# Gated attention from a context, then shared and top-2 routed experts

A Trainium2 kernel in raw Bass, and a series of changes to it. Each change is traced through the code, then its result is given.

Each of four batches is normalised, mixed by an attention matrix built from the projected context, added back under a tanh gate, and normalised again. Matrix products split each fp32 operand into a high and a low part and add three TensorE matmuls in PSUM; ScalarE, or a DMA for the expert weights, writes the high part, and VectorE or GpSimd subtracts it to get the low part. The shared expert's steps are woven into the attention stages and into the top-2 routing that VectorE computes after them, token rows are scattered by expert into `xs_dram`, and 39 row tiles pass through the routed experts while GpSimd refills a three-slot ring of split weights through `raw`. The five engine programs run in parallel, and explicit semaphores order them and their DMAs.

## The inputs

The reference program's inputs, by name, type and shape:

~~~text
x: float32 [4, 512, 512]
ctx_1024: float32 [4, 512, 256]
g_xattn: float32 [1]
g_ffn: float32 [1]
L0_xattn_Wq: float32 [128, 256]
L0_xattn_bq: float32 [128]
L0_xattn_Wk: float32 [128, 256]
L0_xattn_bk: float32 [128]
L0_ffn_gate_w: float32 [8, 512]
L0_ffn_router_bias: float32 [8]
L0_ffn_W1: float32 [8, 512, 352]
L0_ffn_W3: float32 [8, 512, 352]
L0_ffn_W2: float32 [8, 352, 512]
L0_ffn_sw1: float32 [704, 512]
L0_ffn_sw3: float32 [704, 512]
L0_ffn_sw2: float32 [512, 704]
~~~

## The kernel

This version passes the check below. Parts that the changes do not touch are left out, as marked.

~~~python
from contextlib import ExitStack
import concourse.bass as bass
from concourse import mybir
P = 128
B, L, D = 4, 512, 512
C, DQ = 256, 128
E, F = 8, 352
KC = D // P
CC = C // P
TB = L // P
TT = B * TB
FCH = [128, 128, 96]
W13, W2C = KC * 2 * F, len(FCH) * D
WC = W13 + W2C
PIECES = [(0, W13 // 2), (W13 // 2, W13 // 2), (W13, W2C)]
PARTS = 8
PART = 2 * WC // PARTS
RAW = 3 * W2C
RING = 3
RT = (2 * TT * P + E * (P - 1)) // P
EPS = 1e-5
ORDER = """N0 N1 Q0 Q1 U0 L0 L1 X0 E0 U1 V0 E1 D0 X1 N2 D1 A0 W0 L2 U2 V1 E2 A1 X2 N3 D2 W1 L3 E3 U3 V2 A2 D3
# ... lines 23 to 26 left out
ALU = mybir.AluOpType
ACT = mybir.ActivationFunctionType
AX = mybir.AxisListType.X
def flamingo_kernel(nc, x, ctxT, wqk, bqk, gwT, rbias, gates, wall, out, xn_dram, xs_dram, ys_dram):
    x_t = x.rearrange("b (t p) d -> p b t d", p=P)
    out_t = out.rearrange("b (t p) d -> (b t) p d", p=P)
    xn_t = xn_dram.rearrange("(t p) d -> t p d", p=P)
    xs_t = xs_dram.rearrange("(t p) d -> t p d", p=P)
    ys_t = ys_dram.rearrange("(t p) d -> t p d", p=P)
    with ExitStack() as es:
        def sem(name):
            return es.enter_context(nc.semaphore(name))
        place = {"at": (nc.sbuf_base + 31) // 32 * 32}
        def sb(name, shape, dt, at=None):
            n = 4
            for s in shape[1:]:
                n *= s
            off = place["at"] if at is None else at
            t = nc.alloc_sbuf_tensor_at(name, shape, dt, offset=off)
            if at is None:
                place["at"] += (n + 31) // 32 * 32
            return t
# ... lines 49 to 116 left out
        xT_h = sb("xT_h", [P, KC, P], F32R)
        xT_l = sb("xT_l", [P, KC, P], F32R)
        xd_at = place["at"]
        xd = sb("xd", [P, 4, D], F32)
        score = sb("score", [P, TT, E], F32)
        sel = sb("sel", [P, TT, E], F32)
        top8 = sb("top8", [P, TT, 8], F32)
        idx8 = sb("idx8", [P, TT, 8], U32)
        idxf = sb("idxf", [P, TT, 2], F32)
        one_hot = [sb(f"one_hot{k}", [P, TT, E], F32) for k in range(2)]
        mask = sb("mask", [P, TT * E], F32R)
        ones = sb("ones", [P, P], F32R)
        tmp = sb("tmp", [P, TT, E], F32)
        cnt = sb("cnt", [P, TT, E], F32)
        pre = [sb(f"pre{k}", [P, TT, E], F32) for k in range(2)]
        picked = sb("picked", [P, 2, TT], F32)
        wsum = sb("wsum", [P, TT], F32)
        weight = sb("weight", [P, 2, TT], F32)
        ntile = sb("ntile", [P, E], F32)
        first = sb("first", [P, E], F32)
        first_r = sb("first_r", [P, E], F32)
        slot_f = sb("slot_f", [P, TT], F32)
        slot = sb("slot", [P, 2, TT], U32)
        passed = sb("passed", [P, RT + 1, E - 1], F32)
        tile_f = sb("tile_f", [P, 2, RT + 1], F32)
        tile_tab = sb("tile_tab", [P, 2, RT + 1], I32)
        free_tab = sb("free_tab", [P, E], I32)
        assert place["at"] <= 229376, place["at"]
        place["at"] = xd_at
        ysb = sb("ysb", [P, 2, D], F32)
        bank = [es.enter_context(nc.psum_tensor(f"bank{i}", [P, 512], F32)) for i in range(8)]
        s_const = sem("s_const")
        s_pool_c = sem("s_pool_c")
        s_zero = sem("s_zero")
        s_fill = sem("s_fill")
        s_wqk_h, s_wqk_l = sem("s_wqk_h"), sem("s_wqk_l")
        s_tanh = sem("s_tanh")
        s_x, s_ctx = sem("s_x"), sem("s_ctx")
        s_ctx_h, s_ctx_l = sem("s_ctx_h"), sem("s_ctx_l")
        s_q_ps, s_q_h, s_q_l = sem("s_q_ps"), sem("s_q_h"), sem("s_q_l")
        s_bn1, s_rstd1, s_lnx = sem("s_bn1"), sem("s_rstd1"), sem("s_lnx")
        s_lx_ps, s_lx_h, s_lx_l = sem("s_lx_ps"), sem("s_lx_h"), sem("s_lx_l")
        s_e_ps, s_max, s_exp, s_rsum, s_att = (sem(f"s_{n}") for n in ("e_ps", "max", "exp", "rsum", "att"))
        s_at_ps, s_at_h, s_at_l = sem("s_at_ps"), sem("s_at_h"), sem("s_at_l")
        s_xm_ps, s_x1 = sem("s_xm_ps"), sem("s_x1")
        s_bn2, s_rstd2, s_xn = sem("s_bn2"), sem("s_rstd2"), sem("s_xn")
        s_xn_st = [sem(f"s_xn_st{k}") for k in range(2)]
        s_xt_ps, s_xt_h, s_xt_l = sem("s_xt_ps"), sem("s_xt_h"), sem("s_xt_l")
        s_lg_ps, s_lg = sem("s_lg_ps"), sem("s_lg")
        s_dve, s_pool = sem("s_dve"), sem("s_pool")
        s_score = sem("s_score")
        s_mask, s_rank_ps, s_route, s_slot = sem("s_mask"), sem("s_rank_ps"), sem("s_route"), sem("s_slot")
        s_xd = [sem(f"s_xd{k}") for k in range(4)]
        s_sc = [sem(f"s_sc{k}") for k in range(4)]
        s_wraw = [sem(f"s_wraw{k}") for k in range(3)]
        s_whi = [sem(f"s_whi{k}") for k in range(3)]
        s_wlo, s_shared = sem("s_wlo"), sem("s_shared")
        s_xs = [sem(f"s_xs{k}") for k in range(2)]
        s_xT_ps, s_xT_h, s_xT_l = sem("s_xT_ps"), sem("s_xT_h"), sem("s_xT_l")
        s_h1, s_h3, s_silu, s_g = sem("s_h1"), sem("s_h3"), sem("s_silu"), sem("s_g")
        s_th = sem("s_th")
        s_gT_ps, s_gT_h, s_gT_l = sem("s_gT_ps"), sem("s_gT_h"), sem("s_gT_l")
        s_y, s_yacc, s_ycp = sem("s_y"), sem("s_yacc"), sem("s_ycp")
        s_yst = [sem(f"s_yst{k}") for k in range(2)]
        s_gy = [sem(f"s_gy{k}") for k in range(8)]
        s_comb = sem("s_comb")
        s_out = sem("s_out")
        b_h1, b_h3, b_gT, b_y, b_xT = bank[0], bank[1], bank[2], bank[3:5], bank[5]
        b_of = {n: bank[4 + k] for k, names in enumerate((
            "Q0 E0 E2 A2 M2 T2", "Q1 E1 A1 A3 M3 T3", "L0 A0 L3 M0 T0 G", "L1 L2 E3 M1 T1")) for n in names.split()}
        b_rank = bank[6:8]
        f = lambda ap: ap.bitcast(F32)
        def wait_alone(eng, semaphore, value):
            value = eng.to_reg(value)
            eng.wait_ge(s_pool_c, 2)
            eng.wait_ge(semaphore, value)
        block = es.enter_context(nc.Block())
        @block.sync
        def _(sp):
            ctx_t = ctxT.rearrange("b (c p) l -> p b c l", p=P)
            def load_ctx(b):
                dst = ctx_f[:, :].rearrange("p (o c l) -> p o c l", o=1, c=CC)
                sp.dma_start(dst, ctx_t[:, bass.ds(b, 1)]).then_inc(s_ctx, 16)
            def load_x(b):
                dst = acc[:, b * TB * D:(b + 1) * TB * D].rearrange("p (t d) -> p t d", t=TB)
                sp.dma_start(dst, x_t[:, b]).then_inc(s_x, 16)
            for k in range(2):
                sp.sem_inc(s_xn_st[k], 16)
            load_ctx(0)
            sp.dma_start(wqk_f.rearrange("p (c n) -> p c n", c=CC), wqk.rearrange("(c p) n -> p c n", p=P)).then_inc(s_const, 16)
            load_x(0)
            sp.dma_start(bias_qk[:, :], bqk).then_inc(s_const, 16)
            sp.dma_start(gw_f[:, :].rearrange("p (c n) -> p c n", c=KC), gwT.rearrange("(c p) n -> p c n", p=P)).then_inc(s_const, 16)
            sp.dma_start(rb[:, :], rbias).then_inc(s_const, 16)
            sp.dma_start(gate_in[:, :], gates).then_inc(s_const, 16)
            for b in range(1, B):
                sp.wait_ge(s_x, 16 * b)
                load_x(b)
            def attention_io(b, more):
                if more:
                    sp.wait_ge(s_ctx_l, b + 1)
                    load_ctx(b + 1)
                for t in range(TB):
                    sp.wait_ge(s_xn, b * TB + (t + 1))
                    sp.dma_start(xn_t[bass.ds(b * TB + t, 1)].rearrange("o p d -> p o d"),
                                 rows[:, t % 2:t % 2 + 1, :]).then_inc(s_xn_st[t % 2], 16)
            attention_io(0, True)
            sp.wait_ge(s_zero, 1)
            sp.dma_start(xs_dram.rearrange("(t p) d -> p t d", p=P),
                         zero[:, :].rearrange("p (o d) -> p o d", o=1).broadcast_to([P, RT, D])).then_inc(s_fill, 16)
            with sp.Fori(1, B - 1) as b:
                attention_io(b, True)
            attention_io(B - 1, False)
            def load_xs(t, k):
                sp.dma_start(xs[:, k:k + 1, :], xs_t[bass.ds(t, 1)].rearrange("o p d -> p o d")).then_inc(s_xs[k], 16)
            sp.wait_ge(s_xm_ps, TT)
            for k in range(2):
                sp.wait_ge(s_xn_st[k], 16 + 16 * TT // 2)
            for t in range(TT):
                k = t % 4
                if t >= 4:
                    sp.wait_ge(s_sc[k], 32 * (t // 4))
                sp.dma_start(xd[:, k, :], xn_t[t]).then_inc(s_xd[k], 16)
            for k in range(4):
                sp.wait_ge(s_sc[k], 2 * 16 * TT // 4)
            for t in range(4):
                if t >= 2:
                    sp.wait_ge(s_xT_ps, t - 1)
                load_xs(t, t % 2)
            def store_y(t, k):
                sp.wait_ge(s_ycp, t + 3)
                sp.dma_start(ys_t[bass.ds(t, 1)].rearrange("o p d -> p o d"), ysb[:, k:k + 1, :]).then_inc(s_yst[k], 16)
            with sp.Fori(0, (RT - 5) // 2) as j:
                for k in range(2):
                    sp.wait_ge(s_xT_ps, j * 2 + (k + 3))
                    load_xs(j * 2 + (k + 4), k)
                    store_y(j * 2 + k, k)
            for t in range((RT - 5) // 2 * 2, RT):
                if t + 4 < RT:
                    sp.wait_ge(s_xT_ps, t + 3)
                    load_xs(t + 4, t % 2)
                store_y(t, t % 2)
            for t in range(TT):
                sp.wait_ge(s_comb, t + 1)
                sp.dma_start(out_t[t], acc[:, t * D:(t + 1) * D]).then_inc(s_out, 16)
            sp.wait_ge(s_out, 16 * TT)
        @block.gpsimd
        def _(pool):
            gp = nc.gpsimd
            for k in range(2):
                pool.sem_inc(s_yst[k], 16)
            gp.memset(ident[:, :], 0.0).then_inc(s_pool_c, 1)
            gp.memset(zero[:, :], 0.0).then_inc(s_zero, 1)
            pool.wait_ge(s_pool_c, 1)
            gp.affine_select(out=ident[:, :], in_=ident[:, :], compare_op=ALU.not_equal, fill=1.0,
                             base=0, pattern=[[-1, P]], channel_multiplier=1).then_inc(s_pool_c, 1)
            gp.memset(neg_half[:, :], -0.5).then_inc(s_pool_c, 1)
            imprecise = dict(channel_multiplier=0, allow_small_or_imprecise_dtypes=True)
            gp.iota(iota_e[:, :], pattern=[[1, E]], base=0, **imprecise)
            gp.iota(iota_t[:, :], pattern=[[1, RT + 1]], base=0, **imprecise)
            gp.iota(iota_k[:, :], pattern=[[P, TT]], base=0, **imprecise)
            gp.memset(below[:, :, :], 1.0).then_inc(s_pool_c, 1)
            gp.memset(step_r[:, :], 1.0).then_inc(s_pool_c, 1)
            gp.memset(upper_f[:, :], 1.0).then_inc(s_pool_c, 1)
            pool.wait_ge(s_pool_c, 6)
            for e in range(1, E):
                if (e + 2) % RING == 0:
                    gp.memset(step_r[:, e - 1:e], 1.0 - RING)
            gp.affine_select(out=below[:, :, :], in_=below[:, :, :], compare_op=ALU.is_gt, fill=0.0,
                             base=0, pattern=[[1, E], [-1, E]], channel_multiplier=0)
            gp.affine_select(out=upper_f[:, :], in_=upper_f[:, :], compare_op=ALU.is_gt, fill=0.0,
                             base=0, pattern=[[1, P]], channel_multiplier=-1).then_inc(s_pool_c, 1)
            def context_lo(b):
                pool.wait_ge(s_ctx_h, b + 1)
                gp.tensor_tensor(ctx_l[:, :, :].rearrange("p c l -> p (c l)"), ctx_f[:, :],
                                 f(ctx_h[:, :, :].rearrange("p c l -> p (c l)")), ALU.subtract).then_inc(s_ctx_l, 1)
            def rstd_1(b):
                wait_alone(pool, s_bn1, b + 1)
                gp.tensor_scalar(ve[:, :], mv[:, :, 1], EPS, None, ALU.add).then_inc(s_pool, 1)
                gp.tensor_scalar(mv[:, :, 0], mv[:, :, 0], -1.0, None, ALU.mult).then_inc(s_pool, 1)
                pool.wait_ge(s_pool, b * 9 + 2)
                gp.tensor_tensor(rstd[:, :], ve[:, :], neg_half[:, :], ALU.pow).then_inc(s_pool, 1)
                pool.wait_ge(s_pool, b * 9 + 3)
                gp.tensor_tensor(nb[:, :], mv[:, :, 0], rstd[:, :], ALU.mult).then_inc(s_rstd1, 1)
            def rstd_2(b, t):
                two = slice(t, t + 2)
                wait_alone(pool, s_bn2, b * TB + (t + 2))
                gp.tensor_scalar(ve2[:, two], mv2[:, two, 1], EPS, None, ALU.add).then_inc(s_pool, 1)
                gp.tensor_scalar(mv2[:, two, 0], mv2[:, two, 0], -1.0, None, ALU.mult).then_inc(s_pool, 1)
                pool.wait_ge(s_pool, b * 9 + (5 + 3 * (t // 2)))
                gp.tensor_tensor(rstd2[:, two], ve2[:, two], neg_half[:, two], ALU.pow).then_inc(s_pool, 1)
                pool.wait_ge(s_pool, b * 9 + (6 + 3 * (t // 2)))
                gp.tensor_tensor(nb2[:, two], mv2[:, two, 0], rstd2[:, two], ALU.mult).then_inc(s_rstd2, 1)
            def load_part(i):
                if i >= 2:
                    pool.wait_ge(s_shared, i - 1)
                part = slice(i * PART, (i + 1) * PART)
                pool.dma_start(raw[:, i % 2 * PART:(i % 2 + 1) * PART], wall[:, part]).then_inc(s_wraw[i % 2], 16)
                pool.dma_start(ring_h[:, part], wall[:, part]).then_inc(s_whi[i % 2], 16)
            def split_part(i):
                part = slice(i * PART, (i + 1) * PART)
                pool.wait_ge(s_wraw[i % 2], 16 * (i // 2 + 1))
                pool.wait_ge(s_whi[i % 2], 16 * (i // 2 + 1))
                gp.tensor_tensor(ring_l[:, part], raw[:, i % 2 * PART:(i % 2 + 1) * PART], f(ring_h[:, part]),
                                 ALU.subtract).then_inc(s_shared, 1)
                if i + 2 < PARTS:
                    load_part(i + 2)
            context_lo(0)
            rstd_1(0)
            load_part(0)
            load_part(1)
            for i in range(5):
                split_part(i)
            rstd_2(0, 0)
            split_part(5)
            rstd_2(0, 2)
            split_part(6)
            split_part(7)
            with pool.Fori(1, B) as b:
                context_lo(b)
                rstd_1(b)
                rstd_2(b, 0)
                rstd_2(b, 2)
            def load_raw(e, n):
                lo, w = PIECES[n]
                pool.dma_start(raw[:, n * W2C:n * W2C + w], wall[:, bass.ds(e * WC + lo, w)]).then_inc(s_wraw[n], 16)
            pool.wait_ge(s_xm_ps, TT)
            for n in range(3):
                load_raw(2, n)
            landed = [16 * PARTS // 2, 16 * PARTS // 2, 0]
            def split_weights(e, r, k, more):
                for n, (lo, w) in enumerate(PIECES):
                    pool.dma_start(ring_h[:, bass.ds(r * WC + lo, w)], wall[:, bass.ds(e * WC + lo, w)]).then_inc(s_whi[n], 16)
                for n, (lo, w) in enumerate(PIECES):
                    pool.wait_ge(s_wraw[n], k * 16 + (landed[n] + 16))
                    pool.wait_ge(s_whi[n], k * 16 + (landed[n] + 16))
                    part = bass.ds(r * WC + lo, w)
                    gp.tensor_tensor(ring_l[:, part], raw[:, n * W2C:n * W2C + w], f(ring_h[:, part]),
                                     ALU.subtract).then_inc(s_wlo, 1)
                    if more:
                        pool.wait_ge(s_wlo, k * 3 + (n + 1))
                        load_raw(e + 1, n)
            split_weights(2, 2, 0, True)
            pool.wait_ge(s_fill, 16)
            pool.wait_ge(s_slot, 1)
            for t in range(TT):
                pool.wait_ge(s_xd[t % 4], 16 * (t // 4 + 1))
                for k in range(2):
                    pool.indirect_dma_start(xs_dram, bass.IndirectOffsetOnAxis(slot[:, k, t:t + 1], 0),
                                            xd[:, t % 4, :], None).then_inc(s_sc[t % 4], 16)
            pool.wait_ge(s_y, TT)
            split_weights(3, 0, 1, True)
            split_weights(4, 1, 2, True)
            pool.wait_ge(s_route, 1)
            for e in range(5, E + 2):
                freed = pool.value_load(free_tab[0:1, e - 2:e - 1], min_val=1, max_val=TT + RT)
                wait_alone(pool, s_y, freed)
                split_weights(e, e % RING, e - 2, e < E + 1)
            pool.wait_ge(s_wlo, 3 * E)
            pool.wait_ge(s_yst[0], 16 + 16 * ((RT + 1) // 2))
            pool.wait_ge(s_yst[1], 16 + 16 * (RT // 2))
            for t in range(TT):
                if t >= 4:
                    pool.wait_ge(s_comb, t - 3)
                for k in range(2):
                    q = 2 * (t % 4) + k
                    pool.indirect_dma_start(raw[:, q * D:(q + 1) * D], None, ys_dram,
                                            bass.IndirectOffsetOnAxis(slot[:, k, t:t + 1], 0)).then_inc(s_gy[q], 16)
        @block.scalar
        def _(act):
            a = nc.scalar
            act.wait_ge(s_const, 16 * 5)
            a.activation(wqk_h[:, :, :].rearrange("p c n -> p (c n)"), wqk_f, ACT.Copy).then_inc(s_wqk_h, 1)
            a.activation(gw_h[:, :], gw_f[:, :], ACT.Copy).then_inc(s_wqk_h, 1)
            a.activation(tg[:, :], gate_in[:, :], ACT.Tanh).then_inc(s_tanh, 1)
            def copy_hi(dst, src, ready, count, done):
                act.wait_ge(ready, count)
                a.activation(dst, src, ACT.Copy).then_inc(done, 1)
            def hidden(u):
                act.wait_ge(s_h1, u + 1)
                act.wait_ge(s_g, u + 1)
                a.activation(silu[:, :], b_h1[:, 0:F], ACT.Tanh, scale=0.5).then_inc(s_th, 1)
            def gT_hi(u):
                act.wait_ge(s_gT_ps, u + 1)
                a.activation(gT_h[:, :, :].rearrange("p c n -> p (c n)")[:, 0:2 * P], b_gT[:, 0:2 * P], ACT.Copy)
                a.activation(gT_h[0:FCH[2], 2, :], b_gT[0:FCH[2], 2 * P:3 * P], ACT.Copy).then_inc(s_gT_h, 1)
            def attention(b, shared):
                def tile(t):
                    return acc[:, bass.ds(b * TB * D + t * D, D)]
                def stage_N(t):
                    if t == 0:
                        wait_alone(act, s_rstd1, b + 1)
                    if t < 2:
                        wait_alone(act, s_xn_st[t], b * 32 + 16)
                    a.activation(rows[:, t % 2, :], tile(t), ACT.Identity, bias=nb[:, t:t + 1],
                                 scale=rstd[:, t:t + 1]).then_inc(s_lnx, 1)
                def stage_Q(k):
                    act.wait_ge(s_q_ps, b * 2 + (k + 1))
                    a.activation(qk_h[:, k, :], b_of[f"Q{k}"][:, :], ACT.Identity, bias=bias_qk[:, k:k + 1]).then_inc(s_q_h, 1)
                def stage_L(t):
                    copy_hi(lnxT_h[:, :, t * P:(t + 1) * P], b_of[f"L{t}"][:, :].rearrange("p (c l) -> p c l", c=TB),
                            s_lx_ps, b * TB + (t + 1), s_lx_h)
                def stage_E(t):
                    act.wait_ge(s_max, b * TB + (t + 1))
                    a.activation(att[:, t % 2, :], b_of[f"E{t}"][:, :], ACT.Exp, bias=nmax[:, t:t + 1],
                                 accum_out=esum[:, t:t + 1]).then_inc(s_exp, 1)
                def stage_D(t):
                    act.wait_ge(s_rsum, b * TB + (t + 1))
                    a.activation(att[:, t % 2, :], att[:, t % 2, :], ACT.Copy, scale=rsum[:, t:t + 1]).then_inc(s_att, 1)
                def stage_A(t):
                    copy_hi(attT_h[:, :, t * P:(t + 1) * P], b_of[f"A{t}"][:, :].rearrange("p (c l) -> p c l", c=TB),
                            s_at_ps, b * TB + (t + 1), s_at_h)
                def stage_R(t):
                    if t % 2 == 0:
                        wait_alone(act, s_rstd2, b * 2 + (t // 2 + 1))
                    if t >= 2:
                        wait_alone(act, s_xn_st[t % 2], b * 32 + 32)
                    a.activation(rows[:, t % 2, :], tile(t), ACT.Identity, bias=nb2[:, t:t + 1],
                                 scale=rstd2[:, t:t + 1]).then_inc(s_xn, 1)
                def stage_T(t):
                    copy_hi(xTs_h[:, t, :], b_of[f"T{t}"][:, :], s_xt_ps, b * TB + (t + 1), s_xt_h)
                stages = {"N": stage_N, "Q": stage_Q, "L": stage_L, "E": stage_E, "D": stage_D, "A": stage_A,
                          "R": stage_R, "T": stage_T}
                if shared:
                    stages |= {"U": lambda q: hidden(b * 8 + (q - 8)), "V": lambda q: gT_hi(b * 8 + (q - 8))}
                act.wait_ge(s_ctx, b * 16 + 16)
                a.activation(ctx_h[:, :, :].rearrange("p c l -> p (c l)"), ctx_f[:, :], ACT.Copy).then_inc(s_ctx_h, 1)
                for name in ORDER:
                    if name[0] in stages:
                        stages[name[0]](int(name[1]))
            act.sem_inc(s_g, 1)
            act.sem_inc(s_ycp, 2)
            attention(0, False)
            with act.Fori(1, B) as b:
                attention(b, True)
            act.wait_ge(s_lg, B)
            act.wait_ge(s_xn_st[0], 16 + 16 * TT // 2)
            act.wait_ge(s_xn_st[1], 16 + 16 * TT // 2)
            act.wait_ge(s_fill, 16)
            a.activation(score[:, :, :].rearrange("p t e -> p (t e)"), logits[:, :], ACT.Sigmoid).then_inc(s_score, 1)
            u0 = 8 * (B - 1)
            hidden(u0)
            for q in range(1, 8):
                hidden(u0 + q)
                gT_hi(u0 + q - 1)
            def hidden_silu(u):
                act.wait_ge(s_h1, u + 1)
                act.wait_ge(s_g, u + 1)
                a.activation(silu[:, :], b_h1[:, 0:F], ACT.Silu).then_inc(s_silu, 1)
            def xT_hi(n):
                act.wait_ge(s_xT_ps, n + 1)
                a.activation(xT_h[:, :, :].rearrange("p c n -> p (c n)"), b_xT[:, :], ACT.Copy).then_inc(s_xT_h, 1)
            xT_hi(0)
            hidden_silu(2 * TT)
            gT_hi(2 * TT - 1)
            xT_hi(1)
            def routed(t, k, j, nxt, turn):
                if nxt:
                    hidden_silu(t + (2 * TT + 1))
                gT_hi(t + 2 * TT)
                if turn:
                    xT_hi(t + 2)
                act.wait_ge(s_y, t + (TT + 1))
                act.wait_ge(s_yst[k], j * 16 + 16)
                a.activation(ysb[:, k, :], b_y[k][:, :], ACT.Copy).then_inc(s_ycp, 1)
# ... lines 482 to 487 left out
        def _(dve):
            v = nc.vector
            chain = {"n": 0}
            def link(ins, base=0):
                chain["n"] += 1
                ins.then_inc(s_dve, 1)
                if isinstance(base, int):
                    dve.wait_ge(s_dve, base + chain["n"])
                else:
                    wait_alone(dve, s_dve, base + chain["n"])
# ... lines 498 to 503 left out
            def half(u):
                dve.wait_ge(s_th, u + 1)
                v.scalar_tensor_tensor(out=silu[:, :], in0=silu[:, :], scalar=1.0, in1=b_h1[:, 0:F],
                                       op0=ALU.add, op1=ALU.mult).then_inc(s_silu, 1)
            def shared_product(u):
                dve.wait_ge(s_silu, u + 2)
                dve.wait_ge(s_h3, u + 1)
                v.scalar_tensor_tensor(out=g[:, :], in0=silu[:, :], scalar=0.5, in1=b_h3[:, 0:F],
                                       op0=ALU.mult, op1=ALU.mult).then_inc(s_g, 1)
            def gT_lo(u):
                dve.wait_ge(s_gT_h, u + 1)
                v.tensor_tensor(gT_l[:, :, :].rearrange("p c n -> p (c n)")[:, 0:2 * P], b_gT[:, 0:2 * P],
                                f(gT_h[:, :, :].rearrange("p c n -> p (c n)")[:, 0:2 * P]), ALU.subtract)
                v.tensor_tensor(gT_l[0:FCH[2], 2, :], b_gT[0:FCH[2], 2 * P:3 * P], f(gT_h[0:FCH[2], 2, :]),
                                ALU.subtract).then_inc(s_gT_l, 1)
            def add_shared(n):
                tile = acc[:, bass.ds(n * D, D)]
                dve.wait_ge(s_y, n + 1)
                v.scalar_tensor_tensor(out=tile, in0=b_y[0][:, :], scalar=tg[:, 1:2], in1=tile,
                                       op0=ALU.mult, op1=ALU.add).then_inc(s_yacc, 1)
            def copy_logits(b):
                dve.wait_ge(s_lg_ps, b + 1)
                v.tensor_copy(logits[:, bass.ds(b * TB * E, TB * E)], b_of["G"][:, 0:TB * E]).then_inc(s_lg, 1)
            def sub_hi(dst, src, hi, ready, count, done):
                dve.wait_ge(ready, count)
                v.tensor_tensor(dst, src, f(hi), ALU.subtract).then_inc(done, 1)
            def attention(b, shared):
                chain["n"] = 0
                base = b * per_b
                def tile(t):
                    return acc[:, bass.ds(b * TB * D + t * D, D)]
                def cols(t):
                    return slice(t * P, (t + 1) * P)
                def stage_Q(k):
                    dve.wait_ge(s_q_h, b * 2 + (k + 1))
                    v.scalar_tensor_tensor(out=qk_l[:, k, :], in0=b_of[f"Q{k}"][:, :], scalar=bias_qk[:, k:k + 1],
                                           in1=f(qk_h[:, k, :]), op0=ALU.add, op1=ALU.subtract).then_inc(s_q_l, 1)
                def stage_L(t):
                    sub_hi(lnxT_l[:, :, cols(t)], b_of[f"L{t}"][:, :].rearrange("p (c l) -> p c l", c=TB),
                           lnxT_h[:, :, cols(t)], s_lx_h, b * TB + (t + 1), s_lx_l)
                def stage_E(t):
                    dve.wait_ge(s_e_ps, b * TB + (t + 1))
                    v.tensor_reduce(nmax[:, t:t + 1], b_of[f"E{t}"][:, :], AX, ALU.max, negate=True).then_inc(s_max, 1)
                def stage_D(t):
                    dve.wait_ge(s_exp, b * TB + (t + 1))
                    v.reciprocal(rsum[:, t:t + 1], esum[:, t:t + 1]).then_inc(s_rsum, 1)
                def stage_A(t):
                    sub_hi(attT_l[:, :, cols(t)], b_of[f"A{t}"][:, :].rearrange("p (c l) -> p c l", c=TB),
                           attT_h[:, :, cols(t)], s_at_h, b * TB + (t + 1), s_at_l)
                def stage_M(t):
                    dve.wait_ge(s_xm_ps, b * TB + (t + 1))
                    v.scalar_tensor_tensor(out=tile(t), in0=b_of[f"M{t}"][:, :], scalar=tg[:, 0:1], in1=tile(t),
                                           op0=ALU.mult, op1=ALU.add).then_inc(s_x1, 1)
                    wait_alone(dve, s_x1, b * TB + (t + 1))
                    link(v.bn_stats(st[:, TB + t, :], tile(t)), base)
                    v.bn_aggr(mv2[:, t, :], st[:, TB + t, :]).then_inc(s_bn2, 1)
                def stage_T(t):
                    sub_hi(xTs_l[:, t, :], b_of[f"T{t}"][:, :], xTs_h[:, t, :], s_xt_h, b * TB + (t + 1), s_xt_l)
                stages = {"Q": stage_Q, "L": stage_L, "E": stage_E, "D": stage_D, "A": stage_A, "M": stage_M, "T": stage_T}
                if shared:
                    stages |= {"U": lambda q: half(b * 8 + (q - 8)), "X": lambda q: shared_product(b * 8 + (q - 8)),
                               "V": lambda q: gT_lo(b * 8 + (q - 8)),
                               "W": lambda q: add_shared(b * TB + (q // 2 - TB)) if q % 2 else None}
                wait_alone(dve, s_x, b * 16 + 16)
                for t in range(TB):
# ... lines 569 to 588 left out
            def over(ap, n):
                return ap.rearrange("p (o k) -> p o k", o=1).broadcast_to([P, n, ap.shape[1]])
            dve.wait_ge(s_score, 1)
            dve.wait_ge(s_pool_c, 7)
            link(v.tensor_tensor(sel[:, :, :], score[:, :, :], over(rb[:, :], TT), ALU.add), base)
# ... lines 594 to 608 left out
            def shared_step(q):
                half(u0 + q)
                gT_lo(u0 + q - 1)
                shared_product(u0 + q)
                if q % 2 == 0:
                    add_shared(TT - TB + q // 2 - 1)
# ... lines 615 to 618 left out
            link(v.tensor_tensor(wsum[:, :], picked[:, 0, :], picked[:, 1, :], ALU.add), base)
            link(v.tensor_scalar(wsum[:, :], wsum[:, :], 1e-12, None, ALU.max), base)
            link(v.reciprocal(wsum[:, :], wsum[:, :]), base)
            for k in range(2):
                link(v.tensor_tensor(picked[:, k, :], picked[:, k, :], wsum[:, :], ALU.mult), base)
                link(v.tensor_scalar(weight[:, k, :], picked[:, k, :], tg[:, 1:2], None, ALU.mult), base)
            shared_step(2)
            dve.wait_ge(s_rank_ps, 1)
# ... lines 627 to 640 left out
            link(v.tensor_reduce(first[:, :], less, AX, ALU.add), base)
            link(v.tensor_scalar(first_r[:, :], first[:, :], float(P), None, ALU.mult), base)
            link(v.tensor_tensor(cnt[:, :, :], incl[:, :, :], cnt[:, :, :], ALU.subtract), base)
            link(v.tensor_tensor(cnt[:, :, :], cnt[:, :, :], over(first_r[:, :], TT), ALU.add), base)
            link(v.tensor_tensor(cnt[:, :, :].rearrange("p t e -> p (t e)"), b_rank[0][:, 0:TT * E],
                                 cnt[:, :, :].rearrange("p t e -> p (t e)"), ALU.add), base)
            for k in range(2):
                link(v.tensor_tensor(tmp[:, :, :], one_hot[k][:, :, :], cnt[:, :, :], ALU.mult), base)
                link(v.tensor_reduce(slot_f[:, :], tmp[:, :, :], AX, ALU.add), base)
                link(v.tensor_copy(slot[:, k, :], slot_f[:, :]), base)
            dve.sem_inc(s_slot, 1)
            shared_step(3)
            fe = over(first[:, 1:E], RT + 1)
# ... lines 654 to 660 left out
            link(v.tensor_copy(tile_tab[:, :, :], tile_f[:, :, :]), base)
            link(v.tensor_scalar(first_r[:, :], first[:, :], float(TT), None, ALU.add), base)
            v.tensor_copy(free_tab[:, 2:E], first_r[:, 0:E - 2])
            link(v.tensor_copy(free_tab[:, 0:2], first_r[:, 0:2]), base)
# ... lines 665 to 667 left out
            def xT_lo(n):
                dve.wait_ge(s_xT_h, n + 1)
                v.tensor_tensor(xT_l[:, :, :].rearrange("p c n -> p (c n)"), b_xT[:, :],
                                f(xT_h[:, :, :].rearrange("p c n -> p (c n)")), ALU.subtract).then_inc(s_xT_l, 1)
            def product(u):
                dve.wait_ge(s_silu, u + 2)
                dve.wait_ge(s_h3, u + 1)
                v.tensor_tensor(g[:, :], silu[:, :], b_h3[:, 0:F], ALU.mult).then_inc(s_g, 1)
# ... lines 676 to 680 left out
            def routed(t, nxt, turn):
                gT_lo(t + 2 * TT)
                if nxt:
                    product(t + (2 * TT + 1))
                if turn:
                    xT_lo(t + 2)
# ... lines 687 to 702 left out
        def _(pe):
            t_ = nc.tensor
            def product3(out, pairs):
                n = 0
                for sh, sl, mh, ml in pairs:
                    for s, m in ((sh, mh), (sh, ml), (sl, mh)):
                        o = t_.matmul(out, s, m, start=(n == 0), stop=(n == 3 * len(pairs) - 1))
                        n += 1
                return o
            def turn(dst, src, s):
                for c in range(4):
                    o = t_.transpose(dst[:, c * P:(c + 1) * P], src[:, c * P:(c + 1) * P], ident[:, :])
                o.then_inc(s, 1)
            def up(which, r, xh, xl):
                pairs = []
                for c in range(KC):
                    lo = c * 2 * F + which * F
                    pairs.append((xh[:, c * P:(c + 1) * P], xl[:, c * P:(c + 1) * P],
                                  ring_h[:, bass.ds(r + lo, F)], ring_l[:, bass.ds(r + lo, F)]))
                product3((b_h1, b_h3)[which][:, 0:F], pairs).then_inc((s_h1, s_h3)[which], 1)
            def turn_g(u):
                pe.wait_ge(s_g, u + 2)
                for c, w in enumerate(FCH):
                    o = t_.transpose(b_gT[0:w, c * P:(c + 1) * P], g[:, c * P:c * P + w], ident[:, :])
                o.then_inc(s_gT_ps, 1)
            def down(u, r, k, start, stop):
                pe.wait_ge(s_gT_l, u + 1)
                n, last = 0, 3 * len(FCH) - 1
                for c, w in enumerate(FCH):
                    lo = W13 + c * D
                    mh, ml = ring_h[0:w, bass.ds(r + lo, D)], ring_l[0:w, bass.ds(r + lo, D)]
                    for s, m in ((gT_h[0:w, c, :], mh), (gT_h[0:w, c, :], ml), (gT_l[0:w, c, :], mh)):
                        o = t_.matmul(b_y[k][:, :], s, m, start=(start and n == 0), stop=(stop and n == last))
                        n += 1
                return o
            def shared_up(u, q, which):
                if which == 0:
                    pe.wait_ge(s_silu, u + 1)
                up(which, q % 2 * WC, xTs_h[:, q // 2, :], xTs_l[:, q // 2, :])
            def shared_down(u, q, n):
                if q % 2 == 0:
                    pe.wait_ge(s_yacc, n + 1)
                o = down(u, q % 2 * WC, 0, q % 2 == 0, q % 2 == 1)
                if q % 2:
                    o.then_inc(s_y, 1)
            def attention(b, shared):
                def stage_Q(k):
                    if k == 0:
                        pe.wait_ge(s_ctx_l, b + 1)
                    cols = slice(k * DQ, (k + 1) * DQ)
                    product3(b_of[f"Q{k}"][:, :], [(wqk_h[:, c, cols], wqk_l[:, c, cols], ctx_h[:, c, :], ctx_l[:, c, :])
                                                   for c in range(CC)]).then_inc(s_q_ps, 1)
                def stage_L(t):
                    pe.wait_ge(s_lnx, b * TB + (t + 1))
                    if t == 0 and shared:
                        pe.wait_ge(s_lg, b)
                    if t == 2:
                        pe.wait_ge(s_lx_l, b * TB + 2)
                    if t == 3:
                        pe.wait_ge(s_at_l, b * TB + 1)
                    turn(b_of[f"L{t}"], rows[:, t % 2, :], s_lx_ps)
                def stage_E(t):
                    if t == 0:
                        pe.wait_ge(s_q_l, b * 2 + 2)
                    if t == 3:
                        pe.wait_ge(s_lx_l, b * TB + 3)
                    rs = slice(t * P, (t + 1) * P)
                    product3(b_of[f"E{t}"][:, :], [(qk_h[:, 0, rs], qk_l[:, 0, rs], qk_h[:, 1, :], qk_l[:, 1, :])]).then_inc(s_e_ps, 1)
                def stage_A(t):
                    pe.wait_ge(s_att, b * TB + (t + 1))
                    if t == 0:
                        pe.wait_ge(s_lx_l, b * TB + 1)
                    if t == 3:
                        pe.wait_ge(s_at_l, b * TB + 2)
                    turn(b_of[f"A{t}"], att[:, t % 2, :], s_at_ps)
                def stage_M(t):
                    if t == 0:
                        pe.wait_ge(s_lx_l, b * TB + TB)
                        pe.wait_ge(s_at_l, b * TB + TB)
                    rs = slice(t * P, (t + 1) * P)
                    product3(b_of[f"M{t}"][:, :], [(lnxT_h[:, c, rs], lnxT_l[:, c, rs], attT_h[:, c, :], attT_l[:, c, :])
                                                   for c in range(TB)]).then_inc(s_xm_ps, 1)
                def stage_T(t):
                    pe.wait_ge(s_xn, b * TB + (t + 1))
                    turn(b_of[f"T{t}"], rows[:, t % 2, :], s_xt_ps)
                def stage_G(t):
                    pe.wait_ge(s_xt_l, b * TB + (t + 1))
                    o = product3(b_of["G"][:, t * E:(t + 1) * E],
                                 [(xTs_h[:, t, c * P:(c + 1) * P], xTs_l[:, t, c * P:(c + 1) * P],
                                   gw_h[:, c * E:(c + 1) * E], gw_l[:, c * E:(c + 1) * E]) for c in range(KC)])
                    if t == TB - 1:
                        o.then_inc(s_lg_ps, 1)
# ... lines 795 to 820 left out
            def turn_x(k, landed):
                pe.wait_ge(s_xs[k], landed)
                for c in range(KC):
                    o = t_.transpose(b_xT[:, c * P:(c + 1) * P], xs[:, k, c * P:(c + 1) * P], ident[:, :])
                o.then_inc(s_xT_ps, 1)
# ... lines 826 to 838 left out
            def routed(t, k, j, nxt, turn):
                if nxt:
                    r = pe.value_load(tile_tab[0:1, 0, bass.ds(t + 1, 1)], min_val=0, max_val=(RING - 1) * WC)
                    w = pe.value_load(tile_tab[0:1, 1, bass.ds(t + 1, 1)], min_val=3, max_val=3 * E)
                    pe.wait_ge(s_xT_l, t + 2)
                    pe.wait_ge(s_silu, t + (2 * TT + 2))
# ... lines 845 to 849 left out
                if turn:
                    turn_x(k, j * 16 + 32)
                r0 = pe.value_load(tile_tab[0:1, 0, bass.ds(t, 1)], min_val=0, max_val=(RING - 1) * WC)
                pe.wait_ge(s_ycp, t + 1)
                down(t + 2 * TT, r0, k, True, True).then_inc(s_y, 1)
# ... lines 855 to 859 left out
def kernel(**inputs):
# ... lines 861 to 864 left out
    def expert(w1, w3, w2):
        up = np.concatenate([w1.reshape(KC, P, F), w3.reshape(KC, P, F)], axis=2).transpose(1, 0, 2)
        pad = np.concatenate([w2, np.zeros((len(FCH) * P - F, D), w2.dtype)])
        return np.concatenate([up.reshape(P, W13), pad.reshape(len(FCH), P, D).transpose(1, 0, 2).reshape(P, W2C)], axis=1)
# ... lines 869 to 883 left out
    args = [nc.dram_tensor(k, v.shape, mybir.dt.from_np(v.dtype), kind="ExternalInput").ap() for k, v in arrays.items()]
    args.append(nc.dram_tensor("out", (B, L, D), F32, kind="ExternalOutput").ap())
    args.append(nc.dram_tensor("xn_dram", (TT * P, D), F32, kind="Internal").ap())
    args.append(nc.dram_tensor("xs_dram", (RT * P, D), F32, kind="Internal").ap())
    args.append(nc.dram_tensor("ys_dram", (RT * P, D), F32, kind="Internal").ap())
# ... lines 889 to 891 left out
~~~

## The check

Each version is built for the chip and then run in the instruction-level simulator with its race detector on. The run must end, and the outputs must be finite and agree with the reference within bounds. A version can fail by a data race (a PSUM bank conflict among them), a semaphore race, a deadlock, NaN or inf, wrong values, a read of memory that it has not written, or a refusal by the build. The simulator fills memory that was never written with NaN and refuses most reads of bytes that still belong to an earlier tile.

## Change 1, to the kernel above

~~~diff
--- before.py
+++ after.py
@@ -337,10 +337,29 @@
                 rstd_1(b)
                 rstd_2(b, 0)
                 rstd_2(b, 2)
+            pool.wait_ge(s_score, 1)
+            pool.wait_ge(s_fill, 16)
+            pool.wait_ge(s_xn_st[0], 16 + 16 * TT // 2)
+            pool.wait_ge(s_xn_st[1], 16 + 16 * TT // 2)
+            def scatter(t):
+                if t == 0:
+                    pool.wait_ge(s_slot, 1)
+                pool.wait_ge(s_xd[t % 4], 16 * (t // 4 + 1))
+                for k in range(2):
+                    pool.indirect_dma_start(xs_dram, bass.IndirectOffsetOnAxis(slot[:, k, t:t + 1], 0),
+                                            xd[:, t % 4, :], None).then_inc(s_sc[t % 4], 16)
+            for t in range(TT):
+                k = t % 4
+                if t >= 4:
+                    pool.wait_ge(s_sc[k], 32 * (t // 4))
+                pool.dma_start(xd[:, k, :], xn_t[t]).then_inc(s_xd[k], 16)
+                if t >= 3:
+                    scatter(t - 3)
+            for t in range(TT - 3, TT):
+                scatter(t)
             def load_raw(e, n):
                 lo, w = PIECES[n]
                 pool.dma_start(raw[:, n * W2C:n * W2C + w], wall[:, bass.ds(e * WC + lo, w)]).then_inc(s_wraw[n], 16)
-            pool.wait_ge(s_xm_ps, TT)
             for n in range(3):
                 load_raw(2, n)
             landed = [16 * PARTS // 2, 16 * PARTS // 2, 0]
@@ -357,13 +376,6 @@
                         pool.wait_ge(s_wlo, k * 3 + (n + 1))
                         load_raw(e + 1, n)
             split_weights(2, 2, 0, True)
-            pool.wait_ge(s_fill, 16)
-            pool.wait_ge(s_slot, 1)
-            for t in range(TT):
-                pool.wait_ge(s_xd[t % 4], 16 * (t // 4 + 1))
-                for k in range(2):
-                    pool.indirect_dma_start(xs_dram, bass.IndirectOffsetOnAxis(slot[:, k, t:t + 1], 0),
-                                            xd[:, t % 4, :], None).then_inc(s_sc[t % 4], 16)
             pool.wait_ge(s_y, TT)
             split_weights(3, 0, 1, True)
             split_weights(4, 1, 2, True)
~~~

The pool queue now loads the `xd` tiles and scatters them right after its attention loop, replacing the later scatter and the `s_xm_ps` wait before `load_raw`, while the sync queue keeps its own `xd` loads. Two things are to be checked: whether each `s_xd` count tells `scatter` that its slot of `xd` is settled, and whether `load_raw` starts only after all earlier users of `raw`'s bytes finish.

The sync queue still runs `sp.dma_start(xd[:, k, :], xn_t[t]).then_inc(s_xd[k], 16)` behind `s_xm_ps`, `s_xn_st` and, from tile 4, `s_sc[k]`. The pool queue issues the same transfer behind `s_score`, `s_fill` and `s_xn_st`. Before its loads of tiles 0 to 3, neither loop waits on a count that the other's load raises. Two transfers therefore write `xd[:, 0, :]`, each adding 16 to `s_xd[0]`. The Trainium skill's page "DMA: Bandwidth & Descriptors" lets only a waited completion semaphore order two DMAs, and no such wait stands between these. They race on `xd`.

The counts also lose their meaning: two copies of tile 0 bring `s_xd[0]` to 32, the value `scatter(4)` waits for, before tile 4 has landed. This second fault needs a later tile, so the unordered pair on tile 0 is met first.

The `load_raw` place holds. `rstd_2(3, 2)` has already waited for `s_bn2` at 16, and VectorE's `stage_M` raises that count only behind `s_xm_ps`. The race on `xd` alone breaks the version.

Verdict: it fails with a data race.

Result: the version failed with a data race.

~~~text
RaceCondition: Single-core race (core 0)
WRITE(xd_105) without proper synchronization with prior op WRITE(xd_105) that updates s_xd0 to 16, but this WRITE only waited on s_xd0 >= 0. Both are SDMA packets (numbered per (queue, engine) ring, over the whole run, in the order their producers registered them): prior is packets on HWDGE queue of SP (qSPDynamicHW) engines 0,1,2,3,4,5,6,7,8,9,10,11,12,13,14,15 (#30 on engine 0); current is packets on SWDGE queue 0 (qPoolDynamic) engines 0,1,2,3,4,5,6,7,8,9,10,11,12,13,14,15 (#16 on engine 0): different DMA queues, and nothing but a waited semaphore orders packets across queues. Remedy: wait  [cut]
[cut]
~~~

## Change 2, to the kernel above

~~~diff
--- before.py
+++ after.py
@@ -229,14 +229,6 @@
             attention_io(B - 1, False)
             def load_xs(t, k):
                 sp.dma_start(xs[:, k:k + 1, :], xs_t[bass.ds(t, 1)].rearrange("o p d -> p o d")).then_inc(s_xs[k], 16)
-            sp.wait_ge(s_xm_ps, TT)
-            for k in range(2):
-                sp.wait_ge(s_xn_st[k], 16 + 16 * TT // 2)
-            for t in range(TT):
-                k = t % 4
-                if t >= 4:
-                    sp.wait_ge(s_sc[k], 32 * (t // 4))
-                sp.dma_start(xd[:, k, :], xn_t[t]).then_inc(s_xd[k], 16)
             for k in range(4):
                 sp.wait_ge(s_sc[k], 2 * 16 * TT // 4)
             for t in range(4):
@@ -337,10 +329,29 @@
                 rstd_1(b)
                 rstd_2(b, 0)
                 rstd_2(b, 2)
+            pool.wait_ge(s_score, 1)
+            pool.wait_ge(s_fill, 16)
+            pool.wait_ge(s_xn_st[0], 16 + 16 * TT // 2)
+            pool.wait_ge(s_xn_st[1], 16 + 16 * TT // 2)
+            def scatter(t):
+                if t == 0:
+                    pool.wait_ge(s_slot, 1)
+                pool.wait_ge(s_xd[t % 4], 16 * (t // 4 + 1))
+                for k in range(2):
+                    pool.indirect_dma_start(xs_dram, bass.IndirectOffsetOnAxis(slot[:, k, t:t + 1], 0),
+                                            xd[:, t % 4, :], None).then_inc(s_sc[t % 4], 16)
+            for t in range(TT):
+                k = t % 4
+                if t >= 4:
+                    pool.wait_ge(s_sc[k], 32 * (t // 4))
+                pool.dma_start(xd[:, k, :], xn_t[t]).then_inc(s_xd[k], 16)
+                if t >= 3:
+                    scatter(t - 3)
+            for t in range(TT - 3, TT):
+                scatter(t)
             def load_raw(e, n):
                 lo, w = PIECES[n]
                 pool.dma_start(raw[:, n * W2C:n * W2C + w], wall[:, bass.ds(e * WC + lo, w)]).then_inc(s_wraw[n], 16)
-            pool.wait_ge(s_xm_ps, TT)
             for n in range(3):
                 load_raw(2, n)
             landed = [16 * PARTS // 2, 16 * PARTS // 2, 0]
@@ -357,13 +368,6 @@
                         pool.wait_ge(s_wlo, k * 3 + (n + 1))
                         load_raw(e + 1, n)
             split_weights(2, 2, 0, True)
-            pool.wait_ge(s_fill, 16)
-            pool.wait_ge(s_slot, 1)
-            for t in range(TT):
-                pool.wait_ge(s_xd[t % 4], 16 * (t // 4 + 1))
-                for k in range(2):
-                    pool.indirect_dma_start(xs_dram, bass.IndirectOffsetOnAxis(slot[:, k, t:t + 1], 0),
-                                            xd[:, t % 4, :], None).then_inc(s_sc[t % 4], 16)
             pool.wait_ge(s_y, TT)
             split_weights(3, 0, 1, True)
             split_weights(4, 1, 2, True)
~~~

The `xd` loads move from the sync queue to the pool queue, which now loads and scatters every tile before `load_raw`, with `s_score` waited on instead of `s_xm_ps`. Two things are to be checked: whether `s_score` orders the writes to `xd` and `raw` after every earlier use of their bytes, and whether `s_slot` is reached without the later `split_weights(2, 2, 0, True)`.

The sync loads stood behind `sp.wait_ge(s_xm_ps, TT)` and both `s_xn_st` counts at `16 + 16 * TT // 2`, which is 144. The pool loads keep both 144s. `s_score` comes from the Sigmoid behind `act.wait_ge(s_lg, B)`. The fourth `s_lg` needs `stage_G(3)` of batch 3, hence `s_xt_l` and `s_xn` at 16, `s_rstd2` at 8, `s_bn2` at 16, and `stage_M`'s wait for `s_xm_ps` at 16. So `s_score` carries the dropped condition for `xd`, and for `load_raw` behind it.

Inside the loop, tile `t` waits for `s_sc[k]` at `32 * (t // 4)`, raised by `scatter(t - 4)`, which iteration `t - 1` issued. Four tiles per slot give 128, the sync queue's target.

`dve.sem_inc(s_slot, 1)` follows `shared_step(2)`. The shared products read the ring at `q % 2 * WC`, slots 0 and 1, which the eight `split_part` calls fill before the loop. `split_weights(2, 2, 0, True)` fills slot 2 for routed tiles, whose `tile_tab` VectorE writes after the `s_slot` line. The pool's wait is therefore met.

Verdict: it passes the check.

Result: the version passed the check.

## Change 3, to the kernel above

~~~diff
--- before.py
+++ after.py
@@ -340,7 +340,6 @@
             def load_raw(e, n):
                 lo, w = PIECES[n]
                 pool.dma_start(raw[:, n * W2C:n * W2C + w], wall[:, bass.ds(e * WC + lo, w)]).then_inc(s_wraw[n], 16)
-            pool.wait_ge(s_xm_ps, TT)
             for n in range(3):
                 load_raw(2, n)
             landed = [16 * PARTS // 2, 16 * PARTS // 2, 0]
~~~

The pool queue no longer waits for `s_xm_ps` to reach `TT` before it issues the three `load_raw` transfers for expert 2. Two things are to be checked: whether the last `rstd_2` wait on `s_bn2` orders these transfers after all `TT` increments of `s_xm_ps`, and whether the `split_part` reads of `raw` have finished before the transfers overwrite it.

The pool's attention loop ends with `rstd_2(b, 2)` at `b = 3`, which runs `wait_alone(pool, s_bn2, b * TB + (t + 2))`, a wait for 12 + 4 = 16. VectorE raises `s_bn2` once per `stage_M`, and four batches of four tiles give 16. The call for tile 3 of batch 3 first runs `dve.wait_ge(s_xm_ps, b * TB + (t + 1))`, also 16. The pool therefore cannot leave its loop before `s_xm_ps` is 16, and the removed line asked for nothing more.

`load_part(7)` waits for `s_shared` at 6, so the reads of splits 6 and 7 need another order. Batch 0 leaves `s_pool` at 9. In batch 1, `rstd_1` waits for 11, and the two increments come from Pool instructions behind `split_part(7)`. The Trainium skill's page "GPSIMD Engine Reference" says that a core starts the next instruction after its own share of the previous one, and that an instruction completes when all eight cores are done. At 11 both splits have finished reading `raw`, and `load_raw` is issued later.

Verdict: it passes the check.

Result: the version passed the check.
